# Ternary-weight retention, gated feed-forward and multi-stage softmax attention with normalised, quantised activations

A Trainium2 kernel in raw Bass for eight cores, and a series of changes to it. Each change is traced through the code, then its result is given.

`Prep` turns weights into ternary tiles and transposes them on the tensor engine through `midn`. `Ret` normalises 16 tiles of `x` in place in three `xs` buffers, stores and reloads them, and runs a causal retention whose products accumulate in PSUM; `Ffn` applies the gated feed-forward layer. `Ode` runs eight stages of 512 attention units each: `pe_qk` writes scores to `pS`, ScalarE takes the exponential into `pp`, `pe_av` accumulates values and denominator in `pV`, and `dve_yn` divides them into `hy`. Each engine runs its own instruction stream. Counting semaphores such as `xn`, `av`, `yn_s` and `dv` order the hand-over of buffers and PSUM banks.

## The inputs

The reference program's inputs, by name, type and shape, before any split over the cores:

~~~text
L0_attn_x: float32 [8, 2048, 1024]
L0_attn_Wq: float32 [1024, 1024]
L0_attn_Wk: float32 [1024, 1024]
L0_attn_Wv: float32 [1024, 1024]
L0_attn_Wg: float32 [1024, 1024]
L0_attn_Wo_r: float32 [1024, 1024]
L0_attn_a_r: float32 [1024]
L0_attn_b_r: float32 [1024]
L0_attn_Wqkv: float32 [3072, 1024]
L0_attn_Wo_o: float32 [1024, 1024]
L0_attn_a_o: float32 [1024]
L0_attn_b_o: float32 [1024]
L0_ffn_w_gate: float32 [4096, 1024]
L0_ffn_w_up: float32 [4096, 1024]
L0_ffn_w_down: float32 [1024, 4096]
~~~

## The kernel

This version passes the check below. Parts that the changes do not touch are left out, as marked.

~~~python
import math
import contextlib
import numpy as np
import ml_dtypes
import concourse.bass as bass
import concourse.mybir as mybir
from concourse.bass_utils import run_bass_kernel_spmd
F32 = mybir.dt.float32
BF16 = mybir.dt.bfloat16
F16 = mybir.dt.float16
AX = mybir.AxisListType.X
ALU = mybir.AluOpType
ACT = mybir.ActivationFunctionType
N, D, NT, ND = 2048, 1024, 16, 8
HR, HO, HP, INNER = 8, 16, 8, 4096
NCORE = 8
TENSORS = [("wv", 8), ("wg", 8), ("wq", 8), ("wk", 8), ("wor", 8), ("wgate", 32), ("wup", 32),
           ("wdown", 32), ("wqkv", 24), ("woo", 8)]
TILES = [(name, i) for name, n in TENSORS for i in range(n)]
NTILE = len(TILES)
BASE = {name: TILES.index((name, 0)) for name, _ in TENSORS}
COUNT = dict(TENSORS)
WCOL = {name: i for i, (name, _) in enumerate(TENSORS)}
class Ch:
    def __init__(self, es, nc, name):
        self.h = es.enter_context(nc.semaphore(name))
        self.n = 0
    def inc(self, inst, k=1):
        inst.then_inc(self.h, k)
        self.n += k
        return self.n
class Builder:
    def __init__(self):
# ... lines 34 to 36 left out
        dr = lambda n, s, dt=F32, kind="ExternalInput": \
            nc.dram_tensor(n, s, dt, kind=kind).ap()
# ... lines 39 to 55 left out
        ds = lambda n, s, dt=F32: nc.dram_tensor(n, s, dt, kind="Internal").ap()
# ... lines 57 to 63 left out
    def build(self):
        nc = self.nc
        with contextlib.ExitStack() as es:
            E = es.enter_context
            self.midn = E(nc.sbuf_tensor("midn", [128, 128], BF16))
            self.id16 = E(nc.sbuf_tensor("id16", [128, 128], F16))
            self.one = E(nc.sbuf_tensor("one", [128, 128], F32))
            self.onem = E(nc.sbuf_tensor("onem", [128, 128], F32))
            self.half = E(nc.sbuf_tensor("half", [128, 4], F32))
            self.c1536 = E(nc.sbuf_tensor("c1536", [128, 1], F32))
            self.wsc = E(nc.sbuf_tensor("wsc", [128, 16], F32))
            self.xfa = E(nc.sbuf_tensor("xfa", [128, NT], F32))
            self.xfr = E(nc.sbuf_tensor("xfr", [128, NT], F32))
            self.cst = E(nc.semaphore("cst"))
            self.dc = E(nc.semaphore("dc"))
# ... lines 79 to 145 left out
class Prep:
    RING, LOADS = 40, 8
    def __init__(self, bld, es):
        nc = bld.nc
        self.bld = bld
        E = es.enter_context
        sb = lambda n, s, dt=F32: E(nc.sbuf_tensor("p_" + n, s, dt))
        sem = lambda n: E(nc.semaphore("p_" + n))
# ... lines 154 to 161 left out
        self.pt = [E(nc.psum_tensor(f"p_pt{i}", [128, D], BF16)) for i in range(3)]
        self.pm = E(nc.psum_tensor("p_pm", [128, 16], F32))
# ... lines 164 to 195 left out
    def pe(self, te):
        for j, (name, i) in enumerate(TILES):
            if i == 0:
                c = WCOL[name]
                te.wait_ge(self.tot_s, c + 1)
                te.matmul(self.pm[:, c:c + 1], self.bld.one[:], self.tot[:, c:c + 1],
                          start=True, stop=True).then_inc(self.pm_s)
            te.wait_ge(self.tq, j + 1)
            if j >= 3:
                te.wait_ge(self.ev, j - 2)
            for b in range(8):
                cols = slice(b * 128, (b + 1) * 128)
                ins = te.transpose(self.pt[j % 3][:, cols], self.tern[j % 3][:, cols],
                                   self.bld.midn[:])
            ins.then_inc(self.tp)
    def dve_scale(self, ve, name):
        c, b = WCOL[name], BASE[name]
        cnt = COUNT[name]
        ve.wait_ge(self.as_s, b + cnt)
        ve.reduce_sum(out=self.tot[:, c:c + 1], in_=self.asum[:, b:b + cnt],
                      axis=AX).then_inc(self.tot_s)
        ve.wait_ge(self.pm_s, c + 1)
        self.dv.inc(ve.tensor_scalar(out=self.bld.wsc[:, c:c + 1], in0=self.pm[:, c:c + 1],
                                     scalar1=1.0 / (cnt * 128 * D), scalar2=1e-5,
                                     op0=ALU.mult, op1=ALU.max))
        ve.wait_ge(self.dv.h, self.dv.n)
        ve.tensor_scalar_mul(out=self.thr[:, c:c + 1], in0=self.bld.wsc[:, c:c + 1], scalar1=0.5)
        self.dv.inc(ve.tensor_scalar_mul(out=self.thr[:, 16 + c:17 + c],
                                         in0=self.bld.wsc[:, c:c + 1], scalar1=-0.5))
        ve.wait_ge(self.dv.h, self.dv.n)
    def dve_lt(self, ve, j):
        name, i = TILES[j]
# ... lines 228 to 265 left out
class Bit:
    def bit_init(self, bld, es, pre):
        nc = bld.nc
        self.bld, self.nc, self.pre = bld, nc, pre
        E = es.enter_context
        sb = lambda n, s, dt=F32: E(nc.sbuf_tensor(pre + n, s, dt))
        sem = lambda n: E(nc.semaphore(pre + n))
# ... lines 273 to 299 left out
    def dvw(self, ve, inst):
        self.dv.inc(inst)
        ve.wait_ge(self.dv.h, self.dv.n)
    def plw(self, ge, inst):
        self.pl.inc(inst)
        ge.wait_ge(self.pl.h, self.pl.n)
    def pe_stat(self, te, k):
        te.wait_ge(self.hst, k)
        te.matmul(self.pS[0][:, 0:2], self.bld.onem[:], self.t2[:, 0:2],
                  start=True, stop=True).then_inc(self.gst)
    def dve_stat(self, ve, k, cw, r_out):
        gm, mean = self.gm, self.gm[:, 0:1]
        ve.wait_ge(self.gst, k)
        self.dvw(ve, ve.tensor_copy(out=gm[:, 0:2], in_=self.pS[0][:, 0:2]))
        self.dvw(ve, ve.scalar_tensor_tensor(out=gm[:, 2:3], in0=mean, scalar=mean, in1=gm[:, 1:2],
                                             op0=ALU.mult, op1=ALU.subtract))
        ve.tensor_scalar(out=gm[:, 3:4], in0=gm[:, 2:3], scalar1=-1.0, scalar2=1e-5,
                         op0=ALU.mult, op1=ALU.add).then_inc(self.gv)
        ve.tensor_scalar_mul(out=gm[:, 4:5], in0=mean, scalar1=-1.0)
        self.dvw(ve, ve.tensor_scalar(out=self.mt1[:], in0=self.mn[:], scalar1=mean, scalar2=-1.0,
                                      op0=ALU.subtract, op1=ALU.mult))
        self.dvw(ve, ve.scalar_tensor_tensor(out=self.mm_[:], in0=self.mx[:], scalar=mean,
                                             in1=self.mt1[:], op0=ALU.subtract, op1=ALU.max))
        ve.wait_ge(self.gpw, k)
        self.dvw(ve, ve.tensor_scalar_max(out=self.mc[:], in0=self.mm_[:], scalar1=self.gp[:, 2:3]))
        self.dvw(ve, ve.reciprocal(out=self.rec[:], in_=self.mc[:]))
        self.dvw(ve, ve.tensor_scalar_mul(out=self.stA[:], in0=self.rec[:], scalar1=127.0))
        ve.tensor_scalar(out=self.stB[:], in0=self.stA[:], scalar1=gm[:, 4:5], scalar2=1536.0,
                         op0=ALU.mult, op1=ALU.add).then_inc(self.ab)
        self.dvw(ve, ve.tensor_scalar(out=r_out, in0=self.mc[:], scalar1=self.gp[:, 1:2],
                                      scalar2=cw, op0=ALU.mult, op1=ALU.mult))
# ... lines 331 to 338 left out
    def pool_inv(self, ge, e):
        s = e % 2
        ge.wait_ge(self.mvs, e + 1)
        self.plw(ge, ge.tensor_tensor(out=self.iv[s][:, 0:1], in0=self.mv[s][:, 1:2],
                                      in1=self.half[:, 0:1], op=ALU.pow))
# ... lines 344 to 348 left out
class Ret(Bit):
    UNITS = [(ncc, mt) for ncc in (3, 2, 1, 0) for mt in range(4 * ncc + 4)]
    def __init__(self, bld, es):
        self.bit_init(bld, es, "r_")
        nc, sb, sem = self.nc, self.sb, self.sem
        E = es.enter_context
# ... lines 355 to 376 left out
        self.cw = sb("cw", [128, 8])
        self.ve_ = [sb(f"ve{i}", [128, 2]) for i in range(2)]
        self.pS = [E(nc.psum_tensor(f"r_pS{i}", [128, 1024], F32)) for i in range(2)]
        self.pV = [E(nc.psum_tensor(f"r_pV{i}", [128, 512], F32)) for i in range(2)]
        self.pJ = [E(nc.psum_tensor(f"r_pJ{i}", [128, 512], F32)) for i in range(2)]
        self.half_ = lambda k: self.pS[k // 2][:, (k % 2) * 512:(k % 2 + 1) * 512]
        self.cst = sem("cst")
        self.xl = [sem(f"xl{i}") for i in range(3)]
        self.xst = [sem(f"xst{i}") for i in range(3)]
        self.zst = [sem(f"zst{i}") for i in range(3)]
        self.wA_s, self.wB_s = sem("wA"), sem("wB")
        self.wh_s = [sem("wh0"), sem("wh1")]
        self.rsd, self.xn, self.xr = sem("rsd"), sem("xn"), sem("xr")
        self.fac = sem("fac")
        self.vg, self.vd, self.gd = sem("vg"), sem("vd"), sem("gd")
        self.qk, self.qe, self.ke = sem("qk"), sem("qe"), sem("ke")
        self.sr, self.pa, self.pd, self.av, self.yd = (
            sem("sr"), sem("pa"), sem("pd"), sem("av"), sem("yd"))
        self.pr = sem("pr")
        self.on_act = [mt < 4 * ncc and mt % 2 == 0 for ncc, mt in self.UNITS]
        self.nU = len(self.UNITS)
        self.nA = sum(self.on_act)
        self.last = [i for i, (ncc, mt) in enumerate(self.UNITS) if mt == 4 * ncc + 3]
    def evicted(self, eng, u):
        h, i = divmod(u, self.nU)
# ... lines 402 to 409 left out
    def sp_x(self, sy, src, i, k):
        sy.dma_start(out=self.xs[k % 3][:], in_=src[i * 128:(i + 1) * 128, :]).then_inc(
            self.xl[k % 3], 16)
# ... lines 413 to 419 left out
    def sp(self, sy):
# ... lines 421 to 428 left out
        self.sp_w(sy, self.wA, "wv", self.wA_s)
        self.sp_w(sy, self.wB, "wg", self.wB_s)
        self.sp_wh(sy, 0)
        self.sp_wh(sy, 1)
        for i in range(NT):
            sy.wait_ge(self.xn, i + 1)
            sy.dma_start(out=bld.xn_h[i * 128:(i + 1) * 128, :], in_=self.xs[i % 3][:]).then_inc(
                self.xst[i % 3], 16)
            if i >= 1 and i + 2 < NT:
                k = i - 1
                sy.wait_ge(self.xst[k % 3], 16 * (k // 3 + 1))
                sy.wait_ge(self.sq, k + 1)
                sy.wait_ge(self.xr, k + 1)
                self.sp_x(sy, bld.x_d, k + 3, k + 3)
        for s in range(3):
            sy.wait_ge(self.xst[s], 16 * ((NT + 2 - s) // 3))
        sy.wait_ge(self.sq, NT)
        sy.wait_ge(self.xr, NT)
        for i in range(NT):
            if i >= 3:
                sy.wait_ge(self.qz, i - 2)
            self.sp_x(sy, bld.xn_h, i, NT + i)
        sy.wait_ge(self.vg, 4 * NT)
        self.sp_w(sy, self.wA, "wor", self.wA_s)
        sy.wait_ge(self.qz, NT)
        for i in range(3):
            self.sp_x(sy, bld.xn_h, i, 2 * NT + i)
        for h in range(2, HR):
            sy.wait_ge(self.qk, 8 * (h - 1))
            self.sp_wh(sy, h)
# ... lines 459 to 466 left out
    def pe_t(self, te, k, i):
        te.wait_ge(self.qz, k + 1)
        if i >= 2:
            te.wait_ge(self.tev, k - 1)
        pt = self.pV[i % 2][:].bitcast(F16)
        for j in range(8):
            ins = te.transpose(pt[:, j * 128:(j + 1) * 128],
                               self.yq[k % 3][:, j * 128:(j + 1) * 128], self.bld.id16[:])
        ins.then_inc(self.tq)
    def pe_vg(self, te, i):
        if i == 0:
            te.wait_ge(self.wA_s, 16)
            te.wait_ge(self.wB_s, 16)
        for o in range(4):
# ... lines 481 to 486 left out
            for dt in range(ND):
                ins = te.matmul(self.half_(o), self.xqT[:, dt, i * 128:(i + 1) * 128],
                                w[:, 4 * (o % 2):4 * (o % 2) + 4, dt, :],
                                start=(dt == 0), stop=(dt == ND - 1))
            ins.then_inc(self.vg)
    def pe_qkp(self, te, h, g):
        c, j = divmod(g, 2)
# ... lines 494 to 497 left out
        for dt in range(ND):
            ins = te.matmul(self.pJ[j][:], self.wh[h % 2][:, j, dt, :],
                            self.xqT[:, dt, c * 512:(c + 1) * 512],
                            start=(dt == 0), stop=(dt == ND - 1))
        ins.then_inc(self.qk)
    def pe_qk(self, te, u):
        h, i = divmod(u, self.nU)
        ncc, mt = self.UNITS[i]
        lo = max(mt - 4 * ncc, 0) * 128
        if i == 0:
            te.wait_ge(self.qe, 4 * h + 4)
            te.wait_ge(self.ke, 4 * h + 4)
        te.matmul(self.half_(u % 3)[:, lo:512], self.ks[h % 2][:, mt * 128:(mt + 1) * 128],
                  self.qs[h % 2][:, ncc * 512 + lo:(ncc + 1) * 512],
                  start=True, stop=True).then_inc(self.sr)
    def ybank(self, m):
        return self.half_(3) if m % 2 else self.pV[0][:]
    def pe_av(self, te, u):
        h, i = divmod(u, self.nU)
        ncc, mt = self.UNITS[i]
        m = 4 * h + 3 - ncc
        if mt == 0 and m >= 2:
            te.wait_ge(self.yd, m - 1)
        lo = max(mt - 4 * ncc, 0)
        for j in range(lo, 4):
            ins = te.matmul(self.ybank(m)[:, j * 128:(j + 1) * 128],
                            self.pp[u % 6][:, j * 128:(j + 1) * 128],
                            self.vy[:, mt, h * 128:(h + 1) * 128],
                            start=(mt == 0 and j == 0), stop=(mt == 4 * ncc + 3))
        ins.then_inc(self.av)
    def pe(self, te):
        self.pe_stat(te, 1)
        for i in range(NT):
            self.pe_t(te, i, i)
            if i >= 1:
                te.wait_ge(self.tev, i)
                self.pe_vg(te, i - 1)
        te.wait_ge(self.tev, NT)
        self.pe_vg(te, NT - 1)
        for g in range(8):
            self.pe_qkp(te, 0, g)
        te.wait_ge(self.vd, 2 * NT)
        te.wait_ge(self.gd, 2 * NT)
        self.pe_qk(te, 0)
        self.pe_qk(te, 1)
        for u in range(HR * self.nU):
            h, i = divmod(u, self.nU)
            self.evicted(te, u)
            if h + 1 < HR and i % 5 == 0 and i < 40:
                self.pe_qkp(te, h + 1, i // 5)
            if u + 2 < HR * self.nU:
                self.pe_qk(te, u + 2)
            self.pe_av(te, u)
        te.wait_ge(self.yd, 4 * HR)
        self.pe_stat(te, 2)
        self.pe_t(te, NT, 0)
        self.pe_t(te, NT + 1, 1)
        te.wait_ge(self.wA_s, 32)
        for i in range(NT):
            te.wait_ge(self.tev, NT + i + 1)
            if i >= 2:
                te.wait_ge(self.e2, i - 1)
            elif i == 0:
                te.wait_ge(self.gv, 2)
            for oc in range(2):
                for dt in range(ND):
                    ins = te.matmul(self.pS[i % 2][:, oc * 512:(oc + 1) * 512],
                                    self.yqT[i % 2][:, dt, :], self.wA[:, 4 * oc:4 * oc + 4, dt, :],
                                    start=(dt == 0), stop=(dt == ND - 1))
            ins.then_inc(self.mm)
            if i + 2 < NT:
                self.pe_t(te, NT + i + 2, i + 2)
# ... lines 570 to 574 left out
    def act(self, se):
        for i in range(NT):
            se.wait_ge(self.xn, i + 1)
            if i >= 1:
                se.wait_ge(self.sq, i)
# ... lines 580 to 597 left out
        for u in range(HR * self.nU):
            h, i = divmod(u, self.nU)
            if self.on_act[i]:
                if u >= 6:
                    se.wait_ge(self.av, u - 5)
                se.wait_ge(self.sr, u + 1)
                se.activation(out=self.pp[u % 6][:], in_=self.half_(u % 3),
# ... lines 605 to 629 left out
    def pool(self, ge):
        for i in range(NT):
            s = i % 2
            ge.wait_ge(self.mvs, i + 1)
            self.plw(ge, ge.tensor_scalar(out=self.ve_[s][:, 0:1], in0=self.mv[s][:, 1:2],
                                          scalar1=1e-5, scalar2=None, op0=ALU.add))
            ge.tensor_tensor(out=self.ve_[s][:, 1:2], in0=self.ve_[s][:, 0:1],
                             in1=self.half[:, 1:2], op=ALU.pow).then_inc(self.rsd)
        self.pool_stat(ge, 1)
        for i in range(NT):
# ... lines 640 to 643 left out
    def dve_moments(self, ve, s, src):
        ve.bn_stats(out=self.bst[s][:, 0, :], in_=src[:, 0:512])
        self.dvw(ve, ve.bn_stats(out=self.bst[s][:, 1, :], in_=src[:, 512:1024]))
        ve.bn_aggr(out=self.mv[s][:], in_=self.bst[s][:].rearrange("p a b -> p (a b)")).then_inc(self.mvs)
    def dve_norm(self, ve, i):
        x = self.xs[i % 3]
        ve.wait_ge(self.rsd, i + 1)
        ve.tensor_scalar(out=x[:], in0=x[:], scalar1=self.mv[i % 2][:, 0:1],
                         scalar2=self.ve_[i % 2][:, 1:2], op0=ALU.subtract,
                         op1=ALU.mult).then_inc(self.xn)
        ve.wait_ge(self.xn, i + 1)
        ve.tensor_reduce(out=self.mx[:, i:i + 1], in_=x[:], axis=AX, op=ALU.max)
        ve.tensor_reduce(out=self.mn[:, i:i + 1], in_=x[:], axis=AX, op=ALU.min).then_inc(self.xr)
    def dve_tev(self, ve, k, i, out):
        ve.wait_ge(self.tq, k + 1)
        ve.tensor_scalar_add(out=out, in0=self.pV[i % 2][:].bitcast(F16).rearrange(
            "p (a c) -> p a c", a=8), scalar1=-1536.0).then_inc(self.tev)
    def dve_vd(self, ve, i):
        for o in range(2):
            ve.wait_ge(self.vg, 4 * i + 1 + o)
            ve.tensor_tensor(
                out=self.vy[:, i, o * 512:(o + 1) * 512].rearrange("p (h c) -> p h c", h=4),
                in0=self.half_(o).rearrange("p (h c) -> p h c", h=4),
                in1=self.fv[:, i, 4 * o:4 * o + 4].unsqueeze(2).broadcast_to([128, 4, 128]),
                op=ALU.mult).then_inc(self.vd)
# ... lines 669 to 672 left out
    def dve_yd(self, ve, m):
        h, r = divmod(m, 4)
        ncc = 3 - r
        ve.wait_ge(self.av, self.nU * h + self.last[r] + 1)
        ve.tensor_tensor(
            out=self.vy[:, 4 * ncc:4 * ncc + 4, h * 128:(h + 1) * 128],
            in0=self.ybank(m).rearrange("p (t c) -> p t c", t=4),
            in1=self.fy[:, 4 * ncc:4 * ncc + 4, h:h + 1].broadcast_to([128, 4, 128]),
            op=ALU.mult).then_inc(self.yd)
    def dve_fac(self, ve):
# ... lines 683 to 691 left out
        ve.tensor_tensor(out=self.fv[:], in0=self.gpv[:],
                         in1=self.mt1[:].unsqueeze(2).broadcast_to([128, NT, HR]), op=ALU.mult)
        self.dvw(ve, ve.scalar_tensor_tensor(out=self.rec[:], in0=self.mn[:], scalar=-1.0,
                                             in1=self.mx[:], op0=ALU.mult, op1=ALU.max))
        self.dvw(ve, ve.tensor_scalar_max(out=self.rec[:], in0=self.rec[:], scalar1=1e-5))
# ... lines 697 to 701 left out
    def dve(self, ve):
        wo = self.bld.wsc[:, WCOL["wor"]:WCOL["wor"] + 1]
        ve.memset(self.cw[:, 0:1], 1.0 / 127.0)
        self.dvw(ve, ve.tensor_scalar_mul(out=self.cw[:, 1:2], in0=wo, scalar1=1.0 / 127.0))
        for i in range(NT + 1):
            if i < NT:
                ve.wait_ge(self.xl[i % 3], 16 * (i // 3 + 1))
                if i >= 2:
                    ve.wait_ge(self.rsd, i - 1)
                self.dve_moments(ve, i % 2, self.xs[i % 3])
            if i >= 1:
                self.dve_norm(ve, i - 1)
        ve.wait_ge(self.xr, NT)
        ve.wait_ge(self.sq, NT)
        ve.tensor_reduce(out=self.t2[:, 0:2], in_=self.hs[:], axis=AX, op=ALU.add).then_inc(self.hst)
        self.dve_stat(ve, 1, self.cw[:, 0:1], self.rq[:])
        self.dve_fac(ve)
        for i in range(NT + 1):
            if i < NT:
                self.dve_tev(ve, i, i, self.xqT[:, :, i * 128:(i + 1) * 128])
            if i >= 1:
                self.dve_vd(ve, i - 1)
        for c in range(4):
            self.dve_ke(ve, 0, c)
        for u in range(HR * self.nU):
            h, i = divmod(u, self.nU)
            ncc, mt = self.UNITS[i]
            if not self.on_act[i]:
                if u >= 6:
                    ve.wait_ge(self.av, u - 5)
                ve.wait_ge(self.sr, u + 1)
                lo = max(mt - 4 * ncc, 0) * 128
                src = self.half_(u % 3)[:, lo:512]
                dst = self.pp[u % 6][:, lo:512]
                if mt >= 4 * ncc:
                    ve.tensor_tensor(out=dst, in0=src, in1=self.cm[:, 0:512 - lo],
                                     op=ALU.mult).then_inc(self.pd)
# ... lines 739 to 746 left out
        for i in range(NT + 2):
# ... lines 748 to 755 left out
            if i >= 2:
# ... lines 757 to 763 left out
                self.dv.inc(ve.tensor_reduce(out=self.mn[:, j:j + 1], in_=y, axis=AX, op=ALU.min))
        ve.wait_ge(self.dv.h, self.dv.n)
        ve.wait_ge(self.sq, 2 * NT)
        ve.tensor_reduce(out=self.t2[:, 0:2], in_=self.hs[:], axis=AX, op=ALU.add).then_inc(self.hst)
        self.dve_stat(ve, 2, self.cw[:, 1:2], self.so[:])
        self.dve_tev(ve, NT, 0, self.yqT[0][:])
# ... lines 770 to 790 left out
class Ffn:
    H = NT // 2
    def __init__(self, bld, es):
        nc = bld.nc
        self.bld = bld
        E = es.enter_context
        sb = lambda n, s, dt=F32: E(nc.sbuf_tensor("f_" + n, s, dt))
        sem = lambda n: E(nc.semaphore("f_" + n))
# ... lines 799 to 813 left out
        self.pS = [E(nc.psum_tensor(f"f_pS{i}", [128, 1024], F32)) for i in range(3)]
        self.pT = [E(nc.psum_tensor(f"f_pT{i}", [128, 1024], F16)) for i in range(2)]
# ... lines 816 to 824 left out
    def dvw(self, ve, inst):
        self.dv.inc(inst)
        ve.wait_ge(self.dv.h, self.dv.n)
    def done(self, eng):
        for s in range(3):
# ... lines 830 to 873 left out
    def pe_t(self, te, k):
# ... lines 875 to 877 left out
        for j in range(8):
            cols = slice(j * 128, (j + 1) * 128)
            ins = te.transpose(self.pT[k % 2][:, cols], self.q16[k % 3][:, cols], self.bld.id16[:])
        ins.then_inc(self.tp)
    def pe_gu(self, te, half, ic, i):
        n = (half * 8 + ic) * self.H + i
# ... lines 884 to 889 left out
        for j in range(2):
            for dt in range(ND):
                ins = te.matmul(self.pS[n % 3][:, j * 512:(j + 1) * 512],
                                self.xqT[:, dt, t * 128:(t + 1) * 128],
                                self.w[k % 4][:, 4 * j:4 * j + 4, dt, :],
                                start=(dt == 0), stop=(dt == ND - 1))
        ins.then_inc(self.fm)
    def pe_d(self, te, half, i, it):
        k = half * 12 + 8 + it // 8
# ... lines 899 to 911 left out
        if it == 31:
            ins.then_inc(self.dm)
    def pe(self, te):
        for i in range(NT):
            self.pe_t(te, i)
        te.wait_ge(self.te, NT)
        for half in range(2):
            if half == 1:
                te.wait_ge(self.dg, self.H)
            for ic in range(8):
                for i in range(self.H):
                    self.pe_gu(te, half, ic, i)
            t0 = half * self.H
            for q in range(4):
                self.pe_t(te, NT + 4 * t0 + q)
            for i in range(self.H):
                for it in range(32):
                    self.pe_d(te, half, i, it)
                    if it % 8 == 7 and i + 1 < self.H:
                        self.pe_t(te, NT + 4 * (t0 + i + 1) + it // 8)
# ... lines 932 to 966 left out
    def dve(self, ve):
# ... lines 968 to 974 left out
        for half in range(2):
            for n in range(64 * half, 64 * half + 65):
# ... lines 977 to 984 left out
                if n > 64 * half:
                    ic, i = divmod(n - 1 - 64 * half, self.H)
                    ve.wait_ge(self.fu, n)
                    self.dv.inc(ve.tensor_reduce(out=self.gmx[:, i, ic:ic + 1],
                                                 in_=self.gu[:, i, ic * 512:(ic + 1) * 512], axis=AX,
                                                 op=ALU.max, apply_absolute_value=True))
            ve.wait_ge(self.dv.h, self.dv.n)
            if half == 1:
                ve.wait_ge(self.dg, self.H)
# ... lines 994 to 1004 left out
class Ode(Bit):
    def __init__(self, bld, es):
        self.bit_init(bld, es, "o_")
        nc, sb, sem = self.nc, self.sb, self.sem
        E = es.enter_context
# ... lines 1010 to 1015 left out
        self.kx = [sb(f"kx{i}", [128, N // 2], BF16) for i in range(2)]
        self.vv = [sb(f"vv{i}", [128, NT, 130], BF16) for i in range(2)]
        self.pp = [sb(f"pp{i}", [128, 1024], BF16) for i in range(4)]
        self.wq = [sb(f"wq{i}", [128, 3, ND, 128], BF16) for i in range(2)]
        self.rbc = sb("rbc", [128, N])
        self.yq = [sb(f"yq{i}", [128, D], F16) for i in range(3)]
        self.yqT = [sb(f"yqT{i}", [128, ND, 128], BF16) for i in range(2)]
        self.zt = [sb(f"zt{i}", [128, D]) for i in range(2)]
        self.ac = [sb(f"ac{i}", [128, D]) for i in range(2)]
        self.za = [sb(f"za{i}", [128, D]) for i in range(2)]
        self.uu = sb("uu", [128, 2 * D])
        self.jk = sb("jk", [128, D], BF16)
        self.idf = sb("idf", [128, 128])
        self.lb = sb("lb", [128, 128])
        self.hon = sb("hon", [128, 2])
        self.cw = sb("cw", [128, 4])
        self.negc = [sb(f"negc{i}", [128, 2]) for i in range(2)]
        self.mqk = sb("mqk", [128, 4])
        self.ymx = sb("ymx", [128, NT, HP])
        self.ymn = sb("ymn", [128, NT, HP])
        self.ybn = sb("ybn", [128, 32, 6])
        self.rden = [sb(f"rden{i}", [128, 4]) for i in range(2)]
        self.pS = [E(nc.psum_tensor(f"o_pS{i}", [128, 1024], F32)) for i in range(2)]
        self.pV = [E(nc.psum_tensor(f"o_pV{i}", [128, 512], F32)) for i in range(2)]
        self.pJ = [E(nc.psum_tensor(f"o_pJ{i}", [128, 512], F32)) for i in range(2)]
        self.s_rdy, self.p_rdy, self.av = sem("s_rdy"), sem("p_rdy"), sem("av")
        self.yn_s = sem("yn")
        self.pj_s, self.pjf = sem("pj"), sem("pjf")
        self.lb_s = sem("lb")
        self.dup = [sem("dup0"), sem("dup1")]
        self.wl = [sem("wl0"), sem("wl1")]
        self.cst = sem("cst")
        self.hones = sb("hones", [128, 2])
        self.aO = sb("aO", [128, D])
        self.bO = sb("bO", [128, D])
        self.dcst = sem("dcst")
        self.rd, self.rbm, self.rb = sem("rd"), sem("rbm"), sem("rb")
        self.fo = sem("fo")
        self.zl = [sem("zl0"), sem("zl1")]
# ... lines 1055 to 1059 left out
        self.acc_d = nc.dram_tensor("acc_h", [N, D], F32, kind="Internal").ap()
# ... lines 1061 to 1065 left out
    ZO = {-1: 0, 0: 1, 1: 2, 2: 3, 4: 4, 5: 5, 6: 6, 7: 7}
    LO = {1: 0, 2: 1, 3: 2, 5: 3, 6: 4, 7: 5}
    SO = {0: 0, 1: 1, 2: 2, 4: 3, 5: 4, 6: 5}
# ... lines 1069 to 1073 left out
    def sp(self, sy):
# ... lines 1075 to 1084 left out
        for st in range(8):
            for hp in range(HP):
                L = st * HP + hp
# ... lines 1088 to 1150 left out
    def pe(self, te):
        te.wait_ge(self.cst, 80)
        te.wait_ge(self.dcst, 1)
        for st in range(8):
            self.pe_c(te, st)
            self.pe_a(te, st)
            self.pe_b(te, st)
    def pe_t(self, te, k, i):
# ... lines 1159 to 1162 left out
        for j in range(8):
            ins = te.transpose(pt[:, j * 128:(j + 1) * 128],
                               self.yq[k % 3][:, j * 128:(j + 1) * 128], self.bld.id16[:])
        ins.then_inc(self.tq)
    def pe_proj(self, te, L, kind, c, s):
        hp, b = L % HP, L % 2
        gg = 13 * L + self.gpos(hp, kind, c)
        bank = self.pJ[gg % 2]
        if s == 0:
            if gg >= 2:
                te.wait_ge(self.pjf, gg - 1)
            te.wait_ge(self.wl[b], 48 * (L // 2 + 1))
        if kind != "v":
            ins = te.matmul(bank[:], self.wq[b][:, "qk".index(kind), s, :],
                            self.hqT[:, s, c * 512:(c + 1) * 512], start=(s == 0), stop=(s == 7))
        else:
            t, half = divmod(s, 2)
            tt = 4 * c + t
            for dt in range(4 * half, 4 * half + 4):
                ins = te.matmul(bank[:, t * 128:(t + 1) * 128],
                                self.hqT[:, dt, tt * 128:(tt + 1) * 128],
                                self.wq[b][:, 2, dt, :], start=(dt == 0), stop=(dt == 7))
        if s == 7:
            ins.then_inc(self.pj_s)
    def pe_bound(self, te, L):
        gg = 13 * L + 12
        te.wait_ge(self.lb_s, L + 1)
        te.wait_ge(self.pjf, gg - 1)
        te.matmul(self.pJ[gg % 2][:, 0:2], self.lb[:], self.hon[:],
                  start=True, stop=True).then_inc(self.pj_s)
    def pe_c(self, te, st):
        L = st * HP
# ... lines 1195 to 1199 left out
        for tt in range(NT):
            ins = te.matmul(self.pS[tt // 8][:, (tt % 8) * 128:(tt % 8 + 1) * 128], self.bld.one[:],
                            self.uu[:, tt * 128:(tt + 1) * 128], start=True, stop=True)
            if tt % 8 == 7:
                ins.then_inc(self.rbm)
        for c in range(4):
            te.wait_ge(self.tev, k0 + 4 * c + 4)
# ... lines 1207 to 1215 left out
    def pe_qk(self, te, st, n):
        u = st * 512 + n
        hp, r0 = divmod(n, 64)
        h01, r1 = divmod(r0, 32)
        ncc, r = divmod(r1, 8)
        L, b = st * HP + hp, (st * HP + hp) % 2
        if r0 == 0:
            te.wait_ge(self.dup[b], 64 * (L // 2 + 1))
        q = slice(ncc * 512, (ncc + 1) * 512)
        ev, od = 2 * r * 128, (2 * r + 1) * 128
        x = r * 128
        lo, hi = slice(0, 64), slice(64, 128)
        if h01 == 0:
            te.matmul(self.pS[u % 2][:, 0:512], self.ks[b][lo, ev:ev + 128], self.qs[b][lo, q],
                      start=True, stop=True)
            te.matmul(self.pS[u % 2][:, 512:1024], self.kx[b][hi, x:x + 128], self.qx[b][hi, q],
                      start=True, stop=True).then_inc(self.s_rdy)
        else:
            te.matmul(self.pS[u % 2][:, 0:512], self.kx[b][lo, x:x + 128], self.qx[b][lo, q],
                      start=True, stop=True)
            te.matmul(self.pS[u % 2][:, 512:1024], self.ks[b][hi, od:od + 128], self.qs[b][hi, q],
                      start=True, stop=True).then_inc(self.s_rdy)
    def pe_av(self, te, st, n):
        u = st * 512 + n
        hp, r0 = divmod(n, 64)
        h01, r1 = divmod(r0, 32)
        r = r1 % 8
        m = u // 8
        L, b = st * HP + hp, (st * HP + hp) % 2
        if r0 == 0:
            te.wait_ge(self.pjf, 13 * L + 12)
        if r == 0 and m >= 2:
            te.wait_ge(self.yn_s, m - 1)
        for j in range(2):
            for t in range(4):
                ins = te.matmul(self.pV[m % 2][:, t * 65:(t + 1) * 65],
                                self.pp[u % 4][:, j * 512 + t * 128:j * 512 + (t + 1) * 128],
                                self.vv[b][:, 2 * r + j, h01 * 65:h01 * 65 + 65],
                                start=(r == 0 and j == 0 and t == 0),
                                stop=(r == 7 and j == 1 and t == 3))
        ins.then_inc(self.av)
    @staticmethod
    def steps(i):
        return range(min(96, i * 8 // 5), min(96, (i + 1) * 8 // 5))
    def pe_a(self, te, st):
        self.pe_qk(te, st, 0)
        self.pe_qk(te, st, 1)
        for n in range(512):
            te.wait_ge(self.p_rdy, st * 512 + n + 1)
            if n + 2 < 512:
                self.pe_qk(te, st, n + 2)
            self.pe_av(te, st, n)
            hp, i = divmod(n, 64)
            if hp < 7:
                for s in self.steps(i):
                    g, s8 = divmod(s, 8)
                    self.pe_proj(te, st * HP + hp + 1, "qkv"[g // 4], g % 4, s8)
                if i == 62:
                    self.pe_bound(te, st * HP + hp + 1)
    def pe_b(self, te, st):
        k0 = st * 32 + 16
        self.pe_stat(te, 2 * st + 2)
        self.pe_t(te, k0, 0)
        self.pe_t(te, k0 + 1, 1)
        for i in range(NT):
            te.wait_ge(self.tev, k0 + i + 1)
            if i >= 2:
                te.wait_ge(self.e2, st * 16 + i - 1)
            for oc in range(2):
                for dt in range(ND):
                    ins = te.matmul(self.pS[i % 2][:, oc * 512:(oc + 1) * 512],
                                    self.yqT[i % 2][:, dt, :], self.wo[:, 4 * oc:4 * oc + 4, dt, :],
                                    start=(dt == 0), stop=(dt == ND - 1))
            ins.then_inc(self.mm)
            if i + 2 < NT:
                self.pe_t(te, k0 + i + 2, i + 2)
# ... lines 1292 to 1312 left out
    def act_a(self, se, st):
        for n in range(512):
# ... lines 1315 to 1320 left out
            if u >= 4:
                se.wait_ge(self.av, u - 3)
            se.wait_ge(self.s_rdy, u + 1)
            se.activation(out=self.pp[u % 4][:], in_=self.pS[u % 2][:], func=ACT.Exp, scale=0.125,
                          bias=self.negc[b][:, h01:h01 + 1]).then_inc(self.p_rdy)
    def act_b(self, se, st):
        k0 = st * 32 + 16
# ... lines 1328 to 1389 left out
    def dve_tev(self, ve, k, i, out):
        ve.wait_ge(self.tq, k + 1)
        ve.tensor_scalar_add(out=out, in0=self.pV[i % 2][:].bitcast(F16).rearrange(
            "p (a c) -> p a c", a=8), scalar1=-1536.0).then_inc(self.tev)
    def dve_ctev(self, ve, st, i):
        self.dve_tev(ve, st * 32 + i, i, self.hqT[:, :, i * 128:(i + 1) * 128])
    def dve_pjf(self, ve, L, kind, c):
        hp, b = L % HP, L % 2
        st = L // HP
        gg = 13 * L + self.gpos(hp, kind, c)
        ps = self.pJ[gg % 2]
        ve.wait_ge(self.pj_s, gg + 1)
        if kind == "v":
            ve.tensor_tensor(
                out=self.vv[b][:, 4 * c:4 * c + 4, :].rearrange(
                    "p t (g c) -> p t g c", g=2)[:, :, :, 0:64],
                in0=ps[:].rearrange("p (t g c) -> p t g c", t=4, g=2),
                in1=self.rq[:, 4 * c:4 * c + 4].unsqueeze(2).unsqueeze(3).broadcast_to(
                    [128, 4, 2, 64]),
                op=ALU.mult).then_inc(self.pjf)
        else:
            dst = self.qs[b] if kind == "q" else self.ks[b]
            cs = slice(c * 512, (c + 1) * 512)
            ve.tensor_tensor(out=dst[:, cs], in0=ps[:], in1=self.rbc[:, cs],
                             op=ALU.mult).then_inc(self.pjf)
    def dve_bound(self, ve, L):
        b = L % 2
        ve.wait_ge(self.pjf, 13 * L + 12 if L % HP == 0 else 13 * L + 8)
        ve.tensor_reduce(out=self.mqk[:, 0:1], in_=self.qs[b][:], axis=AX, op=ALU.max,
                         apply_absolute_value=True)
        self.dvw(ve, ve.tensor_reduce(out=self.mqk[:, 1:2], in_=self.ks[b][:], axis=AX, op=ALU.max,
                                      apply_absolute_value=True))
        self.dvw(ve, ve.tensor_mul(out=self.mqk[:, 2:3], in0=self.mqk[:, 0:1],
                                   in1=self.mqk[:, 1:2]))
        ve.tensor_scalar_mul(out=self.lb[:], in0=self.bld.one[:],
                             scalar1=self.mqk[:, 2:3]).then_inc(self.lb_s)
    def dve_negc(self, ve, L):
        gg = 13 * L + 12
        ve.wait_ge(self.pj_s, gg + 1)
        ve.tensor_copy(out=self.negc[L % 2][:], in_=self.pJ[gg % 2][:, 0:2]).then_inc(self.pjf)
    def dve_c(self, ve, st):
        L = st * HP
        ve.wait_ge(self.sq, 16 * (st + 1))
        ve.tensor_reduce(out=self.t2[:, 0:2], in_=self.hs[:], axis=AX,
                         op=ALU.add).then_inc(self.hst)
        self.dve_stat(ve, 2 * st + 1, self.cw[:, 0:1], self.rq[:])
# ... lines 1436 to 1440 left out
            self.dve_ctev(ve, st, i)
        for c in range(4):
            self.dve_pjf(ve, L, "v", c)
            if c < 3:
                for i in range(4 * c + 4, 4 * c + 8):
                    self.dve_ctev(ve, st, i)
            if c == 0:
                ve.wait_ge(self.rb, 2 * st + 2)
            self.dve_pjf(ve, L, "q", c)
            self.dve_pjf(ve, L, "k", c)
        self.dve_bound(ve, L)
        self.dve_negc(ve, L)
    def dve_yn(self, ve, st, m):
        hp, r = divmod(m % 64, 8)
        h01, ncc = divmod(r, 4)
        h = 2 * hp + h01
        pt = self.pV[m % 2][:, 0:260].rearrange("p (a c) -> p a c", c=65)
        rd = self.rden[m % 2]
        ve.wait_ge(self.av, 8 * m + 8)
        self.dvw(ve, ve.reciprocal(out=rd[:].unsqueeze(2), in_=pt[:, :, 64:65]))
        ve.tensor_tensor(out=self.hy[:, 4 * ncc:4 * ncc + 4, h * 64:(h + 1) * 64],
                         in0=pt[:, :, 0:64], in1=rd[:].unsqueeze(2).broadcast_to([128, 4, 64]),
                         op=ALU.mult).then_inc(self.yn_s)
        if h01 == 1:
            blk = self.hy[:, 4 * ncc:4 * ncc + 4, hp * 128:(hp + 1) * 128]
            ve.wait_ge(self.yn_s, m + 1)
            ve.tensor_reduce(out=self.ymx[:, 4 * ncc:4 * ncc + 4, hp:hp + 1], in_=blk, axis=AX,
                             op=ALU.max)
            ve.tensor_reduce(out=self.ymn[:, 4 * ncc:4 * ncc + 4, hp:hp + 1], in_=blk, axis=AX,
                             op=ALU.min)
            for t in range(1):
                self.dv.inc(ve.bn_stats(out=self.ybn[:, hp * 4 + ncc, :], in_=blk))
    def dve_a(self, ve, st):
        for n in range(512):
            if n >= 8 and n % 8 == 0:
                self.dve_yn(ve, st, st * 64 + n // 8 - 1)
            hp, i = divmod(n, 64)
            if hp < 7:
                L = st * HP + hp + 1
                for s in self.steps(i):
                    g, s8 = divmod(s, 8)
                    if s8 == 7:
                        self.dve_pjf(ve, L, "qkv"[g // 4], g % 4)
                        if g == 7:
                            self.dve_bound(ve, L)
                if i == 62:
                    self.dve_negc(ve, L)
        self.dve_yn(ve, st, st * 64 + 63)
    def dve_b(self, ve, st):
        slot = st % 4
        e0 = (st + 1) * 16
        k0 = st * 32 + 16
        if st >= 0:
            ve.wait_ge(self.dv.h, self.dv.n)
            ve.tensor_reduce(out=self.mx[:], in_=self.ymx[:], axis=AX, op=ALU.max)
            ve.tensor_reduce(out=self.mn[:], in_=self.ymn[:], axis=AX, op=ALU.min)
            self.dvw(ve, ve.bn_aggr(out=self.t2[:, 2:4],
                                    in_=self.ybn[:].rearrange("p a b -> p (a b)")))
            self.dvw(ve, ve.scalar_tensor_tensor(out=self.gm[:, 5:6], in0=self.t2[:, 2:3],
                                                 scalar=self.t2[:, 2:3], in1=self.t2[:, 3:4],
                                                 op0=ALU.mult, op1=ALU.add))
            self.dvw(ve, ve.tensor_scalar_mul(out=self.t2[:, 0:1], in0=self.t2[:, 2:3],
                                              scalar1=2.0 ** 14))
            ve.tensor_scalar_mul(out=self.t2[:, 1:2], in0=self.gm[:, 5:6],
                                 scalar1=2.0 ** 14).then_inc(self.hst)
            self.dve_stat(ve, 2 * st + 2, self.cw[:, 2:3] if slot == 2 else self.cw[:, 1:2],
                          self.so[:])
            self.dve_tev(ve, k0, 0, self.yqT[0][:])
        for i in range(NT + 2):
            if st >= 0 and i + 1 < NT:
                if i >= 1:
                    ve.wait_ge(self.mm, st * 16 + i)
                self.dve_tev(ve, k0 + i + 1, i + 1, self.yqT[(i + 1) % 2][:])
            if i < NT:
                self.dve_e2(ve, st, i)
                if st < 7:
                    self.dve_moments(ve, st, i)
            if st < 7:
                if 1 <= i <= NT:
                    self.dve_u(ve, st, i - 1)
                if i >= 2:
                    j = i - 2
                    ve.wait_ge(self.th, e0 + j + 1)
                    ve.tensor_reduce(out=self.mx[:, j:j + 1], in_=self.hy[:, j, :], axis=AX,
                                     op=ALU.max)
                    self.dv.inc(ve.tensor_reduce(out=self.mn[:, j:j + 1], in_=self.hy[:, j, :],
                                                 axis=AX, op=ALU.min))
        ve.wait_ge(self.dv.h, self.dv.n)
    def dve_e2(self, ve, st, i):
        s, slot = i % 2, st % 4
# ... lines 1531 to 1565 left out
    def dve_moments(self, ve, st, i):
        s = i % 2
        z = self.zsrc(st, i)
        ve.bn_stats(out=self.bst[s][:, 0, :], in_=z[:, 0:512])
        self.dvw(ve, ve.bn_stats(out=self.bst[s][:, 1, :], in_=z[:, 512:1024]))
        ve.bn_aggr(out=self.mv[s][:], in_=self.bst[s][:].rearrange("p a b -> p (a b)")).then_inc(self.mvs)
    def dve_u(self, ve, st, i):
        s = i % 2
# ... lines 1574 to 1634 left out
~~~

## The check

Each version is built for the chip and then run in the instruction-level simulator with its race detector on. The run must end, and the outputs must be finite and agree with the reference within bounds. A version can fail by a data race (a PSUM bank conflict among them), a semaphore race, a deadlock, NaN or inf, wrong values, a read of memory that it has not written, or a refusal by the build. The simulator fills memory that was never written with NaN and refuses most reads of bytes that still belong to an earlier tile.

## Change 1, to the kernel above

~~~diff
--- before.py
+++ after.py
@@ -711,7 +711,7 @@
                 self.dve_moments(ve, i % 2, self.xs[i % 3])
             if i >= 1:
                 self.dve_norm(ve, i - 1)
-        ve.wait_ge(self.xr, NT)
+        ve.wait_ge(self.dv.h, self.dv.n)
         ve.wait_ge(self.sq, NT)
         ve.tensor_reduce(out=self.t2[:, 0:2], in_=self.hs[:], axis=AX, op=ALU.add).then_inc(self.hst)
         self.dve_stat(ve, 1, self.cw[:, 0:1], self.rq[:])
@@ -1025,6 +1025,7 @@
         self.za = [sb(f"za{i}", [128, D]) for i in range(2)]
         self.uu = sb("uu", [128, 2 * D])
         self.jk = sb("jk", [128, D], BF16)
+        self.yf = [sb(f"yf{i}", [128, 512], BF16) for i in range(2)]
         self.idf = sb("idf", [128, 128])
         self.lb = sb("lb", [128, 128])
         self.hon = sb("hon", [128, 2])
~~~

The change makes `Ret.dve` wait on `dv` instead of `xr` before the first `t2` reduction, and allocates two unused BF16 buffers `yf` in `Ode`. Two things are to be checked: whether the last `mx` and `mn` reductions of `dve_norm` are complete before `dve_stat` reads those buffers, and whether the two `yf` buffers fit in SBUF beside everything else `Ode` holds.

`dve_norm(ve, 15)` ends with the `mx` and `mn` reductions, and the second still brings `xr` to 16, so both `xr` waits in `sp` are met. The new wait asks for the `dv` count left by `dve_moments`, whose `dvw` has already waited for it, so it holds nothing back. The `t2` reduction reads `hs`, behind `ve.wait_ge(self.sq, NT)`. It increments `hst`, `pe_stat(te, 1)` answers on `gst`, and `dve_stat` waits on `gst` and on two `dvw` results before `in0=self.mn[:]`. The Trainium skill's VectorE page says a semaphore or one intervening instruction removes a same-engine stale read; here both stand between.

The `yf` pair takes 2 × 512 × 2 = 2,048 B per partition. The printed `Ode` tensors total 97,248 B. `qs`, `ks`, `qx`, `hqT`, `wo` and `hy`, sized by their slices at two bytes, add 106,496 B; a four-byte `hy` would already put the starting kernel past 224 KiB. The constants in `build` add 1,748 B. The sum is 207,540 B of the about 208 KiB usable, and the statistic columns such as `mx` need 64 B each.

Verdict: it passes the check.

Result: the version passed the check.

## Change 2, on top of change 1

~~~diff
--- before.py
+++ after.py
@@ -386,7 +386,7 @@
         self.zst = [sem(f"zst{i}") for i in range(3)]
         self.wA_s, self.wB_s = sem("wA"), sem("wB")
         self.wh_s = [sem("wh0"), sem("wh1")]
-        self.rsd, self.xn, self.xr = sem("rsd"), sem("xn"), sem("xr")
+        self.rsd, self.xn = sem("rsd"), sem("xn")
         self.fac = sem("fac")
         self.vg, self.vd, self.gd = sem("vg"), sem("vd"), sem("gd")
         self.qk, self.qe, self.ke = sem("qk"), sem("qe"), sem("ke")
@@ -438,12 +438,11 @@
                 k = i - 1
                 sy.wait_ge(self.xst[k % 3], 16 * (k // 3 + 1))
                 sy.wait_ge(self.sq, k + 1)
-                sy.wait_ge(self.xr, k + 1)
+                sy.wait_ge(self.mvs, k + 1)
                 self.sp_x(sy, bld.x_d, k + 3, k + 3)
         for s in range(3):
             sy.wait_ge(self.xst[s], 16 * ((NT + 2 - s) // 3))
         sy.wait_ge(self.sq, NT)
-        sy.wait_ge(self.xr, NT)
         for i in range(NT):
             if i >= 3:
                 sy.wait_ge(self.qz, i - 2)
@@ -523,7 +522,7 @@
             ins = te.matmul(self.ybank(m)[:, j * 128:(j + 1) * 128],
                             self.pp[u % 6][:, j * 128:(j + 1) * 128],
                             self.vy[:, mt, h * 128:(h + 1) * 128],
-                            start=(mt == 0 and j == 0), stop=(mt == 4 * ncc + 3))
+                            start=(mt == 0 and j == 0), stop=(mt == 4 * ncc + j))
         ins.then_inc(self.av)
     def pe(self, te):
         self.pe_stat(te, 1)
@@ -653,7 +652,7 @@
                          op1=ALU.mult).then_inc(self.xn)
         ve.wait_ge(self.xn, i + 1)
         ve.tensor_reduce(out=self.mx[:, i:i + 1], in_=x[:], axis=AX, op=ALU.max)
-        ve.tensor_reduce(out=self.mn[:, i:i + 1], in_=x[:], axis=AX, op=ALU.min).then_inc(self.xr)
+        self.dv.inc(ve.tensor_reduce(out=self.mn[:, i:i + 1], in_=x[:], axis=AX, op=ALU.min))
     def dve_tev(self, ve, k, i, out):
         ve.wait_ge(self.tq, k + 1)
         ve.tensor_scalar_add(out=out, in0=self.pV[i % 2][:].bitcast(F16).rearrange(
@@ -1040,7 +1039,7 @@
         self.pV = [E(nc.psum_tensor(f"o_pV{i}", [128, 512], F32)) for i in range(2)]
         self.pJ = [E(nc.psum_tensor(f"o_pJ{i}", [128, 512], F32)) for i in range(2)]
         self.s_rdy, self.p_rdy, self.av = sem("s_rdy"), sem("p_rdy"), sem("av")
-        self.yn_s = sem("yn")
+        self.yf_s, self.yt_s, self.yn_s = sem("yf"), sem("yt"), sem("yn")
         self.pj_s, self.pjf = sem("pj"), sem("pjf")
         self.lb_s = sem("lb")
         self.dup = [sem("dup0"), sem("dup1")]
@@ -1248,13 +1247,18 @@
         if r == 0 and m >= 2:
             te.wait_ge(self.yn_s, m - 1)
         for j in range(2):
-            for t in range(4):
-                ins = te.matmul(self.pV[m % 2][:, t * 65:(t + 1) * 65],
-                                self.pp[u % 4][:, j * 512 + t * 128:j * 512 + (t + 1) * 128],
-                                self.vv[b][:, 2 * r + j, h01 * 65:h01 * 65 + 65],
-                                start=(r == 0 and j == 0 and t == 0),
-                                stop=(r == 7 and j == 1 and t == 3))
+            ins = te.matmul(self.pV[m % 2][0:65, :], self.vv[b][:, 2 * r + j, h01 * 65:h01 * 65 + 65],
+                            self.pp[u % 4][:, j * 512:(j + 1) * 512],
+                            start=(r == 0 and j == 0), stop=(r == 7 and j == 1))
         ins.then_inc(self.av)
+    def pe_yt(self, te, m):
+        te.wait_ge(self.yf_s, m + 1)
+        pt = self.pV[m % 2][:].bitcast(BF16)
+        for j in range(4):
+            ins = te.transpose(pt[:, j * 128:j * 128 + 65],
+                               self.yf[m % 2][0:65, j * 128:(j + 1) * 128],
+                               self.bld.midn[0:65, 0:65])
+        ins.then_inc(self.yt_s)
     @staticmethod
     def steps(i):
         return range(min(96, i * 8 // 5), min(96, (i + 1) * 8 // 5))
@@ -1266,6 +1270,8 @@
             if n + 2 < 512:
                 self.pe_qk(te, st, n + 2)
             self.pe_av(te, st, n)
+            if n >= 10 and n % 8 == 2:
+                self.pe_yt(te, st * 64 + (n - 10) // 8)
             hp, i = divmod(n, 64)
             if hp < 7:
                 for s in self.steps(i):
@@ -1273,6 +1279,7 @@
                     self.pe_proj(te, st * HP + hp + 1, "qkv"[g // 4], g % 4, s8)
                 if i == 62:
                     self.pe_bound(te, st * HP + hp + 1)
+        self.pe_yt(te, st * 64 + 63)
     def pe_b(self, te, st):
         k0 = st * 32 + 16
         self.pe_stat(te, 2 * st + 2)
@@ -1451,13 +1458,18 @@
             self.dve_pjf(ve, L, "k", c)
         self.dve_bound(ve, L)
         self.dve_negc(ve, L)
+    def dve_yf(self, ve, m):
+        ve.wait_ge(self.av, 8 * m + 8)
+        if m >= 2:
+            ve.wait_ge(self.yt_s, m - 1)
+        ve.tensor_copy(out=self.yf[m % 2][0:65, :], in_=self.pV[m % 2][0:65, :]).then_inc(self.yf_s)
     def dve_yn(self, ve, st, m):
         hp, r = divmod(m % 64, 8)
         h01, ncc = divmod(r, 4)
         h = 2 * hp + h01
-        pt = self.pV[m % 2][:, 0:260].rearrange("p (a c) -> p a c", c=65)
+        pt = self.pV[m % 2][:].bitcast(BF16).rearrange("p (a c) -> p a c", c=128)[:, 0:4, :]
         rd = self.rden[m % 2]
-        ve.wait_ge(self.av, 8 * m + 8)
+        ve.wait_ge(self.yt_s, m + 1)
         self.dvw(ve, ve.reciprocal(out=rd[:].unsqueeze(2), in_=pt[:, :, 64:65]))
         ve.tensor_tensor(out=self.hy[:, 4 * ncc:4 * ncc + 4, h * 64:(h + 1) * 64],
                          in0=pt[:, :, 0:64], in1=rd[:].unsqueeze(2).broadcast_to([128, 4, 64]),
@@ -1474,7 +1486,9 @@
     def dve_a(self, ve, st):
         for n in range(512):
             if n >= 8 and n % 8 == 0:
-                self.dve_yn(ve, st, st * 64 + n // 8 - 1)
+                self.dve_yf(ve, st * 64 + n // 8 - 1)
+            if n >= 11 and n % 8 == 3:
+                self.dve_yn(ve, st, st * 64 + (n - 11) // 8)
             hp, i = divmod(n, 64)
             if hp < 7:
                 L = st * HP + hp + 1
@@ -1486,6 +1500,7 @@
                             self.dve_bound(ve, L)
                 if i == 62:
                     self.dve_negc(ve, L)
+        self.dve_yf(ve, st * 64 + 63)
         self.dve_yn(ve, st, st * 64 + 63)
     def dve_b(self, ve, st):
         slot = st % 4
~~~

The change drops `xr` for `dv` and `mvs`, sets `stop` per `j` in `Ret.pe_av`, and makes `Ode` accumulate transposed outputs that return through `yf` and `pe_yt`. Two things are to be checked: whether every load `sp` issues into `xs` follows the `dve_norm` reductions of the tile held there, and whether `pV` passes between `pe_av`, `dve_yf`, `pe_yt` and `dve_yn` without early overwrite.

Tile k sits in `self.xs[k % 3]`. `dve_norm` normalises it, increments `xn`, then reads it twice, for `mx` and `mn`; the `mn` reduction now increments only `dv`. `mvs` counts `bn_aggr`, which comes before `dve_norm` of the same tile. Inside the loop `sy.wait_ge(self.xn, i + 1)` still covers k = i − 1, because it asks for tile k + 1's normalisation, issued after tile k's reductions.

After tile 15 there is no later normalisation. Tile 15 lies in `xs[0]`. Before the reload `sp` has `xn` at 16, `xst[0]` at 96 and `sq` at 16, and neither reduction increments any of them. `self.sp_x(sy, bld.xn_h, i, NT + i)` with i = 2 writes `xs[18 % 3]`, again `xs[0]`, and i < 3 skips the `qz` wait.

The `pV` passage holds: `yf_s` follows the copy, `yt_s` the transposes, and `yn_s` gates `pe_av` two groups later. In `Ret.pe_av`, block j does end at `mt == 4 * ncc + j`. The reload of `xs[0]` remains unordered against tile 15's `mn` reduction, which on a chip could take its minimum over another tile's rows.

Verdict: it fails with a data race.

Result: the version failed with a data race.

~~~text
RaceCondition: Single-core race (core 0)
WRITE(r_xs0) without proper synchronization with prior op READ(r_xs0) which is DVE instruction #480, but this WRITE is only synchronized with DVE instructions through #478. The current op is SDMA packets on HWDGE queue of SP (qSPDynamicHW) engines 0,1,2,3,4,5,6,7,8,9,10,11,12,13,14,15 (#383 on engine 0).
Prior Instruction I-55633 : DVE TensorReduce out=[dt.float32@r_mn_set+15:[[16, 128], [1, 1]]] in=[dt.float32@r_xs0_set:[[1024, 128], [1, 1024]]] op=AluOpType.min axis=AxisListType.X  update:S[r_dv]++1
Current Instruction I-948 :  SP DMACopy out=[dt.float32@r_xs0_set:[[1024, 128], [1, 1024]]] in=[dt.float32@xn_h_set+262144:[[1024, 128], [1, 1024]]] queue=qSPDynamicHW mode=Copy oob_is_err=True cce_op=AluOpType.bypass single_packet=False ant_dge_precooked=True  update:S[r_xl0]+=16
~~~

## Change 3, to the kernel above

This one passes the check and is taken as given; later changes start from it.

~~~diff
--- before.py
+++ after.py
@@ -1025,6 +1025,7 @@
         self.za = [sb(f"za{i}", [128, D]) for i in range(2)]
         self.uu = sb("uu", [128, 2 * D])
         self.jk = sb("jk", [128, D], BF16)
+        self.yf = [sb(f"yf{i}", [128, 512], BF16) for i in range(2)]
         self.idf = sb("idf", [128, 128])
         self.lb = sb("lb", [128, 128])
         self.hon = sb("hon", [128, 2])
@@ -1039,7 +1040,7 @@
         self.pV = [E(nc.psum_tensor(f"o_pV{i}", [128, 512], F32)) for i in range(2)]
         self.pJ = [E(nc.psum_tensor(f"o_pJ{i}", [128, 512], F32)) for i in range(2)]
         self.s_rdy, self.p_rdy, self.av = sem("s_rdy"), sem("p_rdy"), sem("av")
-        self.yn_s = sem("yn")
+        self.yf_s, self.yt_s, self.yn_s = sem("yf"), sem("yt"), sem("yn")
         self.pj_s, self.pjf = sem("pj"), sem("pjf")
         self.lb_s = sem("lb")
         self.dup = [sem("dup0"), sem("dup1")]
~~~

## Change 4, on top of change 3

~~~diff
--- before.py
+++ after.py
@@ -1248,13 +1248,18 @@
         if r == 0 and m >= 2:
             te.wait_ge(self.yn_s, m - 1)
         for j in range(2):
-            for t in range(4):
-                ins = te.matmul(self.pV[m % 2][:, t * 65:(t + 1) * 65],
-                                self.pp[u % 4][:, j * 512 + t * 128:j * 512 + (t + 1) * 128],
-                                self.vv[b][:, 2 * r + j, h01 * 65:h01 * 65 + 65],
-                                start=(r == 0 and j == 0 and t == 0),
-                                stop=(r == 7 and j == 1 and t == 3))
+            ins = te.matmul(self.pV[m % 2][0:65, :], self.vv[b][:, 2 * r + j, h01 * 65:h01 * 65 + 65],
+                            self.pp[u % 4][:, j * 512:(j + 1) * 512],
+                            start=(r == 0 and j == 0), stop=(r == 7 and j == 1))
         ins.then_inc(self.av)
+    def pe_yt(self, te, m):
+        te.wait_ge(self.yf_s, m + 1)
+        pt = self.pV[m % 2][:].bitcast(BF16)
+        for j in range(4):
+            ins = te.transpose(pt[:, j * 128:j * 128 + 65],
+                               self.yf[m % 2][0:65, j * 128:(j + 1) * 128],
+                               self.bld.midn[0:65, 0:65])
+        ins.then_inc(self.yt_s)
     @staticmethod
     def steps(i):
         return range(min(96, i * 8 // 5), min(96, (i + 1) * 8 // 5))
@@ -1266,6 +1271,8 @@
             if n + 2 < 512:
                 self.pe_qk(te, st, n + 2)
             self.pe_av(te, st, n)
+            if n >= 10 and n % 8 == 2:
+                self.pe_yt(te, st * 64 + (n - 10) // 8)
             hp, i = divmod(n, 64)
             if hp < 7:
                 for s in self.steps(i):
@@ -1273,6 +1280,7 @@
                     self.pe_proj(te, st * HP + hp + 1, "qkv"[g // 4], g % 4, s8)
                 if i == 62:
                     self.pe_bound(te, st * HP + hp + 1)
+        self.pe_yt(te, st * 64 + 63)
     def pe_b(self, te, st):
         k0 = st * 32 + 16
         self.pe_stat(te, 2 * st + 2)
@@ -1451,13 +1459,18 @@
             self.dve_pjf(ve, L, "k", c)
         self.dve_bound(ve, L)
         self.dve_negc(ve, L)
+    def dve_yf(self, ve, m):
+        ve.wait_ge(self.av, 8 * m + 8)
+        if m >= 2:
+            ve.wait_ge(self.yt_s, m - 1)
+        ve.tensor_copy(out=self.yf[m % 2][0:65, :], in_=self.pV[m % 2][0:65, :]).then_inc(self.yf_s)
     def dve_yn(self, ve, st, m):
         hp, r = divmod(m % 64, 8)
         h01, ncc = divmod(r, 4)
         h = 2 * hp + h01
-        pt = self.pV[m % 2][:, 0:260].rearrange("p (a c) -> p a c", c=65)
+        pt = self.pV[m % 2][:].bitcast(BF16).rearrange("p (a c) -> p a c", c=128)[:, 0:4, :]
         rd = self.rden[m % 2]
-        ve.wait_ge(self.av, 8 * m + 8)
+        ve.wait_ge(self.yt_s, m + 1)
         self.dvw(ve, ve.reciprocal(out=rd[:].unsqueeze(2), in_=pt[:, :, 64:65]))
         ve.tensor_tensor(out=self.hy[:, 4 * ncc:4 * ncc + 4, h * 64:(h + 1) * 64],
                          in0=pt[:, :, 0:64], in1=rd[:].unsqueeze(2).broadcast_to([128, 4, 64]),
@@ -1474,7 +1487,9 @@
     def dve_a(self, ve, st):
         for n in range(512):
             if n >= 8 and n % 8 == 0:
-                self.dve_yn(ve, st, st * 64 + n // 8 - 1)
+                self.dve_yf(ve, st * 64 + n // 8 - 1)
+            if n >= 11 and n % 8 == 3:
+                self.dve_yn(ve, st, st * 64 + (n - 11) // 8)
             hp, i = divmod(n, 64)
             if hp < 7:
                 L = st * HP + hp + 1
@@ -1486,6 +1501,7 @@
                             self.dve_bound(ve, L)
                 if i == 62:
                     self.dve_negc(ve, L)
+        self.dve_yf(ve, st * 64 + 63)
         self.dve_yn(ve, st, st * 64 + 63)
     def dve_b(self, ve, st):
         slot = st % 4
~~~

The change makes `Ode.pe_av` accumulate 65 rows by 512 columns, which `dve_yf` copies to `yf` and `pe_yt` transposes back into `pV` for `dve_yn`. Two things are to be checked: whether the waits on `yf_s`, `yt_s` and `yn_s` order each reuse of `pV` and `yf` without a cycle, and whether BF16 transposes through `midn` give `dve_yn` the right quotients.

`pe_av` of group m opens on `yn_s` ≥ m − 1, so `dve_yn` of m − 2 has left that bank. `dve_yf` waits for `av` at 8m + 8, and for `yt_s` ≥ m − 1 before it reuses `yf[m % 2]`; `pe_yt` waits for `yf_s` ≥ m + 1 before it overwrites the sums. With m counted within a stage, PE issues `pe_yt` at n = 8m + 10, `dve_yf` stands at 8m + 8 and `dve_yn` at 8m + 11, while `pe_av` needs that quotient only at 8m + 16. Each wait points to an earlier step. The loops cover groups 0 to 62, and the calls after them cover 63 on both engines.

Each transpose writes 65 BF16 columns from `j * 128`, a 4-byte boundary. The Trainium skill's PSUM page says an odd count zeroes the next half-word; that is column 65, while `dve_yn` reads 0 to 64. Such two-byte transposes never accumulate, so four share the bank. Values and denominator pass through the same `midn`. `pp` and `vv` are BF16 already, and `yq` afterwards keeps only steps of 1/127 of the largest centred value.

Verdict: it passes the check.

Result: the version passed the check.
